# A change to a kernel

A Trainium2 kernel in Tile. Each change is traced through the code before it is run; then its result is given, and at the end why.

## The inputs

From the reference program:

~~~python
kernel_name = 'mk_xattn_ffn_d2_seqx_r4_1d46a8'
~~~

The reference program's inputs, by name, type and shape:

~~~text
x: float32 [2, 1024, 256]
ctx_1024: float32 [2, 77, 256]
fside_1x1xSxS2_0: float32 [1, 1, 1024, 77]
mask_BxSxS2_if1: int32 [2, 1024, 77]
L0_xattn_Wq: float32 [256, 256]
L0_xattn_Wk: float32 [256, 256]
L0_xattn_Wv: float32 [256, 256]
L0_xattn_Wo: float32 [256, 256]
L0_ffn_router_w: float32 [32, 256]
L0_ffn_router_bias: float32 [32]
L0_ffn_gate_w: float32 [32, 128, 256]
L0_ffn_up_w: float32 [32, 128, 256]
L0_ffn_down_w: float32 [32, 256, 128]
L0_ffn_sgate_w: float32 [512, 256]
L0_ffn_sup_w: float32 [512, 256]
L0_ffn_sdown_w: float32 [256, 512]
L1_xattn_Wq: float32 [256, 256]
L1_xattn_bq: float32 [256]
L1_xattn_Wk: float32 [256, 256]
L1_xattn_bk: float32 [256]
L1_xattn_Wv: float32 [256, 256]
L1_xattn_bv: float32 [256]
L1_xattn_Wo: float32 [256, 256]
L1_xattn_bo: float32 [256]
L1_ffn_gate_w: float32 [8, 256]
L1_ffn_gate_b: float32 [8]
L1_ffn_expert_bias: float32 [8]
L1_ffn_w1: float32 [8, 256, 1024]
L1_ffn_b1: float32 [8, 1024]
L1_ffn_w2: float32 [8, 1024, 256]
L1_ffn_b2: float32 [8, 256]
~~~

## The kernel

This version passes the check below. Parts that the changes do not touch are left out, as marked.

~~~python
from contextlib import ExitStack
import concourse.bass as bass
import concourse.bass_isa as bass_isa
import concourse.tile as tile
from concourse import mybir
from concourse.masks import make_identity
from concourse._compat import with_exitstack
F32 = mybir.dt.float32
I32 = mybir.dt.int32
BF16 = mybir.dt.bfloat16
F16 = mybir.dt.float16
AF = mybir.ActivationFunctionType
ALU = mybir.AluOpType
AX = mybir.AxisListType
PSUM = bass.MemoryType.PSUM
P = 128
D = 256
KC = D // P
B = 2
S = 1024
N = B * S
NT = N // P
TPB = S // P
NB = N // 512
H = 16
DH = D // H
HG = 8
NG = H // HG
SK = 77
RW = HG * SK
NV = (RW + P - 1) // P
E0, F0, HS0, TOPK = 32, 128, 512, 4
E1, F1 = 8, 1024
NS0 = N * TOPK // P + E0 - 1
NS1 = N // P + E1 - 1
NP = H // 2
KR = 3 * 2 * DH
VW = DH + 1
# ... lines 39 to 44 stand in the diff
EPS = 1e-5
class Step:
    def __init__(self, eng, cost, need=(), acq=(), rel=(), ev=(), lat=0.0, wait=True):
        self.eng, self.cost, self.lat, self.wait = eng, cost, lat, wait
        self.need, self.acq, self.rel, self.ev = need, acq, rel, ev
def _on(eng):
    return lambda cost, **k: Step(eng, cost, **k)
PE, ACT, DVE, POOL, SYNC = (_on(e) for e in ("pe", "act", "dve", "pool", "sync"))
HOP = 0.14
FAR = 1e9
class Plan:
    def __init__(self, caps, slack=0.0):
        self.slack = slack
        self.bufs = {k: [0.0] * n for k, n in caps.items()}
        self.events, self.free, self.chains = {}, {}, []
    def add(self, prio, gen, after=0.0):
        c = [prio, gen, after, None]
        self.advance(c)
        self.chains.append(c)
# ... lines 64 to 68 left out
    def start(self, c):
        st = c[3]
        t = max(c[2], self.free.get(st.eng, 0.0))
        for e in st.need:
# ... lines 73 to 76 left out
    def run(self):
        while True:
            self.chains = [c for c in self.chains if c[3] is not None]
            if not self.chains:
                return max(self.free.values())
            starts = [(self.start(c), c[0], n) for n, c in enumerate(self.chains)]
            first = {}
            for t, _, n in starts:
                e = self.chains[n][3].eng
                first[e] = min(t, first.get(e, FAR))
            best = {}
            for t, prio, n in starts:
                e = self.chains[n][3].eng
                if t <= first[e] + self.slack:
                    best[e] = min(best.get(e, (FAR, 0, 0.0)), (prio, n, t))
            t, n = min((b[2], b[1]) for b in best.values())
            c = self.chains[n]
            assert t < FAR, [(c[0], c[3].eng, c[3].need, c[3].acq) for c in self.chains]
            st = c[3]
            for b in st.acq:
                self.bufs[b].remove(min(self.bufs[b]))
            self.free[st.eng] = t + st.cost
            end = t + st.cost + st.lat + HOP
            for b in st.rel:
                self.bufs[b].append(end)
            for e in st.ev:
                self.events[e] = end
            c[2] = end if st.wait else t
            self.advance(c)
@with_exitstack
def tile_xattn_ffn(ctx: ExitStack, tc: tile.TileContext, t_in, out):
    nc = tc.nc
    const = ctx.enter_context(tc.tile_pool(name="const", bufs=1))
    small = ctx.enter_context(tc.tile_pool(name="small", bufs=4))
    dram = ctx.enter_context(tc.tile_pool(name="dram", bufs=1, space=bass.MemoryType.DRAM))
    hd = dram.tile([N, D + E0], F32, tag="hd", name="hd")
    hx = dram.tile([N, 2 * D], F32, tag="hx", name="hx")
    yd = dram.tile([NS0 * P, D], F32, tag="yd", name="yd")
    x = const.tile([P, NT, D], F32, tag="x", name="x")
    ctxT = const.tile([P, KC, B, SK], F32, tag="ctx", name="ctx")
    def load_x(t0, t1):
        nc.sync.dma_start(x[:, t0:t1, :], t_in["x"][:, t0:t1, :])
    ident = const.tile([P, P], F32, tag="ident", name="ident")
    make_identity(nc, ident)
    nhalf = const.tile([P, 8], F32, tag="nhalf", name="nhalf")
    nc.gpsimd.memset(nhalf, -0.5)
    hp = small.tile([P, 1], I32, tag="hp", name="hp", bufs=1)
    nc.gpsimd.iota(hp, pattern=[[0, 1]], base=0, channel_multiplier=1)
    nc.vector.tensor_scalar(hp, hp, 4, 1, ALU.arith_shift_right, ALU.bitwise_and)
    pmask = const.tile([P, 2], F32, tag="pmask", name="pmask")
    nc.vector.tensor_copy(pmask[:, 1:2], hp)
    nc.vector.tensor_scalar(pmask[:, 0:1], pmask[:, 1:2], -1.0, 1.0, ALU.mult, ALU.add)
    selk = const.tile([P, 4, 2, KR], F16, tag="selk", name="selk")
# ... lines 130 to 134 left out
    vm = const.tile([P, B * NG, VC // VW], F32, tag="vm", name="vm")
    selv = const.tile([SK, NV, P], F16, tag="selv", name="selv")
# ... lines 137 to 163 left out
        yield DVE(0.5, ev=["selv"])
# ... lines 165 to 207 left out
    def ln_begin(t0, nt):
        d = dict(t0=t0, nt=nt)
        for nm, sh in (("st", [P, nt, 6]), ("mv", [P, nt, 2]), ("v", [P, nt]), ("r0", [P, nt]), ("q", [P, nt])):
            d[nm] = small.tile(sh, F32, tag=f"ln{nm}{nt}", name="ln" + nm)
# ... lines 212 to 281 left out
        yield SYNC(0.1, lat=3.0)
# ... lines 283 to 296 left out
    def attn_prep(l, o, ap, wk, bank, tag, w, maski=None):
# ... lines 298 to 302 left out
        yield PE(2.1, acq=[tag])
# ... lines 304 to 338 left out
        yield ACT(0.5, ev=["sq"])
        k16 = wk.tile([P, 2, NG, B * SK], F16, tag="k16", name="k16", bufs=1)
        nc.scalar.activation(k16[:, 0], kT, AF.Copy, scale=sk)
        yield DVE(0.4, rel=[tag] if l == 0 else [])
# ... lines 343 to 363 left out
        yield PE(3.4, acq=[tag])
# ... lines 365 to 385 left out
        yield DVE(0.6, rel=[tag] if l == 0 else [])
# ... lines 387 to 411 left out
        yield ACT(0.6, ev=["wo"])
        nc.scalar.activation(w[:, 3], w[:, 3], AF.Copy, scale=iv)
    ATT_BUFS = dict(mm=2, sc=2, po=1, r=1, a=5, p16=3, pT=5, lnh=2, hT=2, q16=2, QS=2, oN=3, oT=3, route=2, rlnh=2, ln=4, ssg=2, h16=1)
    def attention(l, op, sli, pools, plan, add_y=None):
        work, ps_mm, ps_sc, ps_o, ps_r = pools
# ... lines 417 to 420 left out
        p16s = [work.tile([P, 2, NV * P], F16, tag=f"p16_{i}", name="p16", bufs=1) for i in range(3)]
        for p16 in p16s:
            nc.gpsimd.memset(p16[:, :, RW:], 0.0)
        turns = [0]
        def gathers(t):
            for k in range(TOPK):
                yield POOL(
                    1.04, need=[] if k else ["yd"], lat=1.8, ev=[("gx", t)] if k == TOPK - 1 else [],
                )
                nc.gpsimd.indirect_dma_start(
                    x[:, t, :], None, yd,
                    bass.IndirectOffsetOnAxis(ap=sli[:, t, k : k + 1], axis=0),
                    compute_op=ALU.add,
                )
        def block(m):
            t0 = BT * m
            for i in range(BT):
# ... lines 438 to 446 left out
                if i == 0:
                    d = ln_begin(t0, BT)
                ln_stats(d, i)
            yield from ln_roots(d)
            yield ACT(0.99, acq=["lnh"], rel=["ln"])
            h = work.tile([P, BT, D], F32, tag="lnh", name="lnh", bufs=2)
            for i in range(BT):
                ln_apply(d, i, h[:, i, :])
            yield PE(0.43, acq=["mm"], rel=["lnh"])
            pt = ps_mm.tile([P, BT, KC, P], F32, tag="mm", name="pt")
            for i in range(BT):
                for kc in range(KC):
                    nc.tensor.transpose(pt[:, i, kc, :], h[:, i, kc * P : (kc + 1) * P], ident)
            yield ACT(0.48, acq=["hT"], rel=["mm"])
            hT = work.tile([P, BT, KC, P], F32, tag="hT", name="hT", bufs=2)
            nc.scalar.copy(hT, pt)
            yield PE(1.92, acq=["mm"], rel=["hT"])
            pq = ps_mm.tile([P, NG, BW], F32, tag="mm", name="pq")
            for g in range(NG):
                for kc in range(KC):
                    nc.tensor.matmul(
                        pq[:, g, :].rearrange("p (i c) -> p i c", i=BT),
                        op["wq"][:, kc, g * P : (g + 1) * P], hT[:, :, kc, :],
# ... lines 470 to 476 left out
            yield ACT(0.57, need=["sq"], acq=["q16"])
            q16 = work.tile([P, 2, NG, BW], F16, tag="q16", name="q16", bufs=2)
            nc.scalar.activation(q16[:, 0], pq, AF.Copy, scale=op["sq"])
            yield DVE(0.66, rel=["mm"])
            nc.vector.scalar_tensor_tensor(q16[:, 1], pq, op["sq"], q16[:, 0], ALU.mult, ALU.subtract)
            c = slice(m * BW, (m + 1) * BW)
# ... lines 483 to 487 left out
            for i, hl in enumerate((0, 0, 1)):
# ... lines 489 to 491 left out
        def unit(t, g):
            u = t * NG + g
            m = t // BT
            yield PE(
                0.51, need=["KS0", "KS1", ("QS", m)] + ([("sc", u - 1)] if u else []), acq=["sc"],
                ev=[("sc", u)], rel=["QS"] if u % per == per - 1 else [],
            )
            KS, q = op["KS"], QS[m]
            sc = ps_sc.tile([P, HG, P], F32, tag="sc", name="sc")
            c = slice((t % BT) * P, (t % BT + 1) * P)
            for i in range(2):
                for j in range(2):
                    pr = 4 * g + 2 * i + j
                    nc.tensor.matmul(
                        sc[:, 2 * (2 * i + j) : 2 * (2 * i + j) + 2, :SK], q[:, pr, c],
# ... lines 507 to 509 left out
                if l == 1:
                    nc.tensor.matmul(
                        sc[:, 4 * i : 4 * i + 4, :SK], ident_b,
                        op["mask"][:, t : t + 1, :].to_broadcast([P, HG // 2, SK]),
                        start=False, stop=True,
                    )
            sck = sc[:, :, :SK]
            mx = small.tile([P, HG], F32, tag="mx", name="mx", bufs=8)
            mxb = mx[:, :, None].to_broadcast([P, HG, SK])
            if l == 0:
                yield DVE(0.71, acq=["a"], rel=["sc"])
                a = work.tile([P, HG, SK], F32, tag="a", name="a", bufs=5)
                nc.vector.scalar_tensor_tensor(
                    a, sck, op["beta"], op["bias"][:, t % TPB, None, :].to_broadcast([P, HG, SK]),
# ... lines 524 to 527 left out
                yield POOL(1.31)
                nc.gpsimd.tensor_tensor(a, a, mxb, ALU.subtract)
            else:
                yield DVE(0.71)
                nc.vector.tensor_reduce(mx, sck, AX.X, ALU.max)
                yield DVE(0.71, acq=["a"], rel=["sc"])
                a = work.tile([P, HG, SK], F32, tag="a", name="a", bufs=5)
                nc.vector.tensor_tensor(a, sck, mxb, ALU.subtract)
            yield ACT(0.7)
            nc.scalar.activation(a, a, AF.Exp, scale=1.0 if l == 0 else op["beta"])
            af = a.rearrange("p h k -> p (h k)")
            yield ACT(0.61, acq=["p16"])
# ... lines 540 to 547 stand in the diff
            yield PE(0.37, need=["VB"], acq=["po"], rel=["pT"])
            qi = (t // TPB) * NG + g
            VB = op["VB"]
            po = ps_o.tile([P, HG, VW], F32, tag="po", name="po")
            pf = po.rearrange("p h d -> p (h d)")
            order = [(j, 0, 0) for j in (0, 2, 4, 1, 3)]
            order += [(j, a, b) for j in range(NV) for a, b in ((0, 1), (1, 0))]
            for n, (j, a, b) in enumerate(order):
                r = min(P, RW - j * P)
# ... lines 557 to 565 left out
            yield DVE(
                0.2, acq=["oN"] if g == 0 else [], need=[("o", u - 1)] if g else [],
# ... lines 568 to 571 left out
            nc.vector.tensor_tensor(
                outs[t][:, g * P : (g + 1) * P].rearrange("p (h d) -> p h d", d=DH),
                po[:, :, :DH], rs[:, :, None].to_broadcast([P, HG, DH]), ALU.mult,
            )
        def output(t):
            yield PE(0.22, need=[("o", t * NG + g) for g in range(NG)], acq=["mm"], rel=["oN"])
            o = outs.pop(t)
            pt = ps_mm.tile([P, KC, P], F32, tag="mm", name="pt")
            for kc in range(KC):
                nc.tensor.transpose(pt[:, kc, :], o[:, kc * P : (kc + 1) * P], ident)
            yield ACT(0.27, acq=["oT"], rel=["mm"])
            oT = work.tile([P, KC, P], F32, tag="oT", name="oT")
            nc.scalar.copy(oT, pt)
            yield PE(1.4, need=["wo"], acq=["mm"], rel=["oT"])
            pw = ps_mm.tile([P, D], F32, tag="mm", name="pw")
            for kc in range(KC):
                nc.tensor.matmul(
                    pw, oT[:, kc, :], op["wo"][:, kc, :], start=(kc == 0), stop=False
                )
            if l == 1:
                nc.tensor.matmul(pw, ones_b[:, :P], op["bo3"], start=False, stop=False)
# ... lines 593 to 608 stand in the diff
        yield PE(0.3, acq=[tag], need=["consts"] + ([("ms", g - 1)] if g else []))
        R = ps.tile([P, nt, ne], F32, tag="mm", name="R")
        mms = [(0, ustr, mk)]
        for t in range(nt - 1):
            mms.append((
                t + 1, ones_b[:, :P],
                mask[:, t0 + t : t0 + t + 1, :].to_broadcast([P, nt - 1 - t, ne]),
            ))
        for q in range(g):
            mms.append((0, ones_b[:, :P], k["msum"][:, q, None, :].to_broadcast([P, nt, ne])))
        for n, (t, a, b) in enumerate(mms):
            nc.tensor.matmul(R[:, t:, :], a, b, start=(n == 0), stop=(n == len(mms) - 1))
        big = 0.17 if kk > 1 else 0.1
        yield DVE(big, ev=[("ms", g)])
        with nc.allow_low_precision(reason="integers up to 16"):
# ... lines 624 to 626 left out
        yield DVE(big, rel=[tag])
# ... lines 628 to 630 left out
        m = work.tile([P, nt, 8], F32, tag=f"mr{ne}", name="mr", bufs=2)
        if kk > 1:
            V = work.tile([P, nt, ne], F32, tag=f"Vr{ne}", name="Vr", bufs=2)
            nc.vector.tensor_tensor(V, mk, ebase[:, None, :].to_broadcast([P, nt, ne]), ALU.mult)
# ... lines 635 to 643 left out
        pi = work.tile([P, nt, kk], I32, tag=f"pi{ne}", name="pi", bufs=2)
# ... lines 645 to 647 left out
        yield DVE(0.08, ev=[("pf", g)])
        pf = work.tile([P, nt * kk], F16, tag=f"pf{ne}", name="pf", bufs=2)
        nc.vector.tensor_copy(pf, pi.rearrange("p t k -> p (t k)"))
        k["pf"][g] = pf
    def home(k, t0, nt, m, work):
        ts = slice(t0, t0 + nt)
# ... lines 654 to 656 left out
        nc.vector.tensor_tensor(e, mk, rev[:, None, :].to_broadcast([P, nt, E1]), ALU.mult)
# ... lines 658 to 661 left out
        j = work.tile([P, nt], I32, tag="hmj", name="hmj", bufs=2)
# ... lines 663 to 671 left out
        nc.vector.scalar_tensor_tensor(q, j, float(E1 - 1), r, ALU.add, ALU.subtract)
        yield DVE(0.08)
        nc.vector.tensor_tensor(q, q, k["go"][:, ts], ALU.mult)
        yield DVE(0.08, ev=[("at", t0)])
        nc.vector.tensor_tensor(k["at"][:, ts], q, r, ALU.add)
    def places(k, g, t0, nt):
# ... lines 678 to 681 left out
        yield DVE(size, need=[("pf", g), "consts"])
        nc.vector.tensor_tensor(
            oa, iota_e[:, :, : nt * kk], pf[g][:, None, :].to_broadcast(sh), ALU.is_equal
        )
        yield DVE(size, ev=[("oa", g)], rel=["route"])
# ... lines 687 to 691 left out
        nc.vector.tensor_tensor(oa, oa, tk[:, None, :].to_broadcast(sh), ALU.mult)
    def slots(k, ng, work, ps, tag):
        ne, kk, ns, mask = k["ne"], k["kk"], k["ns"], k["mask"]
        yield PE(0.3, acq=[tag])
        cnt = ps.tile([ne, P], F32, tag="mm", name="cnt")
# ... lines 697 to 700 left out
        yield DVE(0.2, rel=[tag])
        ci = work.tile([ne, P], I32, tag=f"ci{ne}", name="ci", bufs=1)
# ... lines 703 to 709 left out
        cb = work.tile([ne, P], BF16, tag=f"cb{ne}", name="cb", bufs=1)
        nc.vector.tensor_copy(cb, ci)
        yield PE(0.3, acq=[tag])
        po = ps.tile([P, 2, ne], F32, tag="mm", name="po")
        nc.tensor.matmul(po, cb, uu[:ne, :, :ne], start=True, stop=True)
        yield DVE(0.15, rel=[tag])
        off = work.tile([P, 2, ne], F32, tag=f"off{ne}", name="off", bufs=1)
        if kk > 1:
            nc.vector.tensor_copy(off, po)
# ... lines 719 to 724 stand in the diff
        ce = work.tile([P, ne], F32, tag=f"ce{ne}", name="ce", bufs=1)
        nc.vector.tensor_scalar(ce, off[:, 1, :], iota_p, None, ALU.is_le)
        es_ = work.tile([P, 1], F32, tag=f"es{ne}", name="es", bufs=1)
        V = work.tile([P, NT, ne], F16 if kk > 1 else F32, tag=f"V{ne}", name="V", bufs=1)
        ob_ = off[:, 0:1, :].to_broadcast([P, NT, ne])
# ... lines 730 to 739 left out
        nc.vector.tensor_scalar(es_, es_, float(ne - 1), None, ALU.min)
        yield PE(0.3, acq=[tag], ev=["pe"], wait=False)
        pe = ps.tile([1, P], F32, tag="mm", name="pe")
        nc.tensor.matmul(pe, es_, ident, start=True, stop=True)
        sf = work.tile([P, NT * kk], F16, tag=f"sf{ne}", name="sf", bufs=1)
        if kk > 1:
# ... lines 746 to 752 left out
            si = work.tile([P, NT, kk], I32, tag=f"si{ne}", name="si", bufs=1)
# ... lines 754 to 756 left out
        else:
            yield DVE(0.08)
            nc.vector.tensor_tensor(m[:, :, 1], m[:, :, 0], k["go"], ALU.mult)
            yield DVE(0.08, need=[("at", RUNS[-1][0])])
            nc.vector.tensor_tensor(sf, m[:, :, 1], k["at"], ALU.add)
        yield DVE(0.2, need=["pe"], rel=[tag], wait=False)
        nc.vector.tensor_copy(k["ei"], pe)
        parts = [
            (g, i, min(8, nt * kk)) for g, (_, nt) in enumerate(RUNS) for i in range(0, nt * kk, 8)
        ]
        for q, (g, i0, n) in enumerate(parts):
            yield DVE(ns * n * 0.00055, acq=["ob"])
            ob = k["pool"].tile([P, 2, D], F32, tag="lnh", name="ob", bufs=2)
            ob = ob.rearrange("p a d -> p (a d)").bitcast(F16)[:, : ns * n]
            ob = ob.rearrange("p (s n) -> p s n", n=n)
            c0 = RUNS[g][0] * kk + i0
            nc.vector.tensor_tensor(
                ob, iota_e[:, :ns, :n], sf[:, None, c0 : c0 + n].to_broadcast([P, ns, n]),
# ... lines 775 to 777 left out
            yield PE(0.06 * n, need=[("oa", g)], acq=[] if q else [tag], rel=["ob"], wait=last)
            if q == 0:
                mp = ps.tile([P, ns], F32, tag="mm", name="mp")
# ... lines 781 to 785 left out
        yield DVE(0.17, rel=[tag])
# ... lines 787 to 789 left out
    def slot_tiles(pool, ne, kk, ns):
        k = dict(ne=ne, kk=kk, ns=ns, pf={}, pool=pool)
        if kk > 1:
            k["sli"] = const.tile([P, NT, kk], I32, tag=f"sli{ne}", name="sli")
        else:
            k["go"] = pool.tile([P, NT], F32, tag="go", name="go")
            k["at"] = pool.tile([P, NT], F32, tag="at", name="at")
# ... lines 797 to 802 stand in the diff
        k["oa"] = [
            pool.tile([P, P, nt * kk], F16, tag=f"oa{ne}_{g}", name="oa")
            for g, (_, nt) in enumerate(RUNS)
        ]
        return k
    def shared_weights(o, wk, wsh, wr):
# ... lines 809 to 816 left out
        yield POOL(0.5)
        nc.gpsimd.partition_all_reduce(m[:, 1, :], m[:, 0, :], P, bass_isa.ReduceOp.absmax)
        sc, inv = yield from pow2(m[:, 1, :], pers, "wss", 2.0 ** -60)
# ... lines 820 to 824 left out
        sh, ih = yield from pow2(gu, pers, "shs", 2.0 ** -60)
# ... lines 826 to 832 left out
        yield DVE(0.3, ev=["wr"])
# ... lines 834 to 837 left out
        nc.vector.tensor_scalar(rf[0], wr, sc[:, 3:4], None, ALU.mult)
        nc.vector.scalar_tensor_tensor(rf[1], wr, sc[:, 3:4], rf[0], ALU.mult, ALU.subtract)
        for i in range(3):
            for c in (slice(0, 512), slice(512, 1024)):
                yield ACT(0.6)
                nc.scalar.activation(wsh[:, i, c], wsh[:, i, c], AF.Copy, scale=sc[:, i : i + 1])
                yield ACT(0.5)
                nc.scalar.copy(w16[:, 0, i, c], wsh[:, i, c])
                yield POOL(1.1, ev=["w16"] if i == 2 and c.start else [])
                nc.gpsimd.tensor_tensor(
                    w16[:, 1, i, c], wsh[:, i, c], w16[:, 0, i, c], ALU.subtract
                )
    HL = ((0, 0), (0, 1), (1, 0))
    def turned(h, ps):
        pt = ps.tile([P, 2, D], F32, tag="mm", name="pt")
# ... lines 853 to 858 left out
    def ln_steps(t0, nt):
        for i in range(nt):
            yield DVE(0.34, need=[("x", t0 + i)], acq=[] if i else ["route"])
# ... lines 862 to 864 left out
        yield from ln_roots(d)
        return d
    def route0(k, t0, nt, hT, work, ps, tag, late):
        o, sc, G, m8, mask = k["sw"], k["sc"], k["G"], k["m8"], k["mask"]
        d = yield from ln_steps(t0, nt)
        for i in range(0, nt, 2):
# ... lines 871 to 876 left out
            yield PE(0.43, acq=[tag], rel=["rlnh"])
            pt = turned(h, ps)
            yield ACT(0.57)
            hi = hT[:, i : i + 2, 0].rearrange("p i c n -> p i (c n)")
            nc.scalar.activation(hi, pt, AF.Copy, scale=2.0 ** 11)
            yield DVE(0.66, rel=[tag], ev=[("hT", t0 // 4)] if i + 2 == nt else [])
            nc.vector.scalar_tensor_tensor(
                hT[:, i : i + 2, 1].rearrange("p i c n -> p i (c n)"), pt, 2.0 ** 11, hi,
                ALU.mult, ALU.subtract,
            )
        yield PE(0.7, need=["wr"], acq=[tag])
        pl = ps.tile([P, nt, E0], F32, tag="mm", name="pl")
        for i in range(nt):
            for n, (a, b) in enumerate(HL):
                for kc in range(KC):
                    nc.tensor.matmul(
                        pl[:, i, :], hT[:, i, a, kc, :], o["wr"][:, b, kc, :],
# ... lines 894 to 896 left out
        ts = slice(t0, t0 + nt)
        yield DVE(0.26, rel=[tag])
        s = work.tile(sh, F32, tag="rs", name="rs", bufs=2)
        nc.vector.scalar_tensor_tensor(
            s, pl, o["il"], o["rb"][:, None, :].to_broadcast(sh), ALU.mult, ALU.add
# ... lines 902 to 906 left out
        nc.vector.tensor_tensor(s, s, m[:, :, None].to_broadcast(sh), ALU.subtract)
# ... lines 908 to 915 left out
        p = sc[:, ts, :E0]
        nc.vector.tensor_tensor(p, s, sm[:, :, None].to_broadcast(sh), ALU.mult)
        yield DVE(0.1 * nt)
        mx = work.tile([P, nt, 8], F32, tag="mx8", name="mx8", bufs=2)
        for i in range(nt):
            nc.vector.max(mx[:, i, :], sc[:, t0 + i, :E0])
# ... lines 922 to 925 left out
        for i in range(nt):
            nc.vector.match_replace(left[:, i, :], m8[:, t0 + i, :], sc[:, t0 + i, :], -8.0)
        yield DVE(0.14)
        nc.vector.tensor_scalar(mask[:, ts, :], left[:, :, :E0], -7.0, None, ALU.is_lt)
    def gates0(k, g, t0, nt):
        ts = slice(t0, t0 + nt)
        yield DVE(0.09, need=[("ms", g)])
# ... lines 933 to 939 left out
        nc.vector.tensor_tensor(
            k["G"][:, ts, :], k["sc"][:, ts, :E0], sm[:, :, None].to_broadcast([P, nt, E0]), ALU.mult
# ... lines 942 to 944 left out
    NHC = HS0 // P
    def shared_products(o, hT, i, c, dst):
        for q, (a, b) in enumerate(HL):
            for kc in range(KC):
                nc.tensor.matmul(
                    dst.rearrange("p (t n) -> p t n", t=4),
                    o["w"][:, b, i, kc * HS0 + c * P : kc * HS0 + (c + 1) * P],
                    hT[:, :, a, kc, :],
                    start=(q == 0 and kc == 0), stop=(q == 2 and kc == KC - 1),
# ... lines 954 to 962 stand in the diff
    def shared_rest(o, hT, sg, wk, ps, tag, bank, done, nm):
        ups = {}
        def hidden(c, pg, g):
            if pg is not None:
                yield ACT(0.6, rel=[bank], acq=["ssg"])
                g = wk.tile([P, 512], F32, tag="ssg", name="ssg", bufs=2)
                nc.scalar.activation(g, pg, AF.Silu, scale=o["ig"])
            yield DVE(0.66, need=[("up", nm, c)], rel=[bank])
            nc.vector.scalar_tensor_tensor(g, ups.pop(c), o["cu"], g, ALU.mult, ALU.mult)
            yield ACT(0.52)
            nc.scalar.copy(h16[:, 0, c, :], g)
            yield DVE(0.6, rel=["ssg"] if pg is not None else [], ev=[("h", nm, c)])
            nc.vector.tensor_tensor(h16[:, 1, c, :], g, h16[:, 0, c, :], ALU.subtract)
        for c in range(NHC):
            pg = None
            if sg is None:
                yield PE(1.28, acq=[bank], need=[("hT", nm), "w16"])
                pg = ps.tile([P, 512], F32, tag=tag, name="pg")
                shared_products(o, hT, 0, c, pg)
            yield hidden(c, pg, None if sg is None else sg[:, c, :])
            yield PE(
                1.28, acq=[bank] if c else [bank, "h16"], need=[] if sg is None else [nm],
                ev=[("up", nm, c)],
            )
            ups[c] = ps.tile([P, 512], F32, tag=tag, name="pu")
# ... lines 988 to 1008 stand in the diff
            t = slice(t0 + i, t0 + i + 2)
            nc.vector.scalar_tensor_tensor(
# ... lines 1011 to 1016 stand in the diff
        ps_u = es.enter_context(tc.tile_pool(name="f0_u", bufs=2, space=PSUM))
        ps_e = es.enter_context(tc.tile_pool(name="f0_e", bufs=1, space=PSUM))
        ps_o = es.enter_context(tc.tile_pool(name="f0_o", bufs=2, space=PSUM))
        st = {}
        def take(s):
            hs = work.tile([P, D + E0], F32, tag="hs", name="hs", bufs=7)
            nc.gpsimd.indirect_dma_start(
                hs, None, hd, bass.IndirectOffsetOnAxis(ap=k["gi"][:, s : s + 1], axis=0),
            )
            st[s] = dict(h=hs)
        def turn(s):
            pt = ps_t.tile([P, KC, P], F32, tag="pt", name="pt")
            for kc in range(KC):
                nc.tensor.transpose(pt[:, kc, :], st[s]["h"][:, kc * P : (kc + 1) * P], ident)
            hT = work.tile([P, KC, P], F32, tag="hsT", name="hsT")
            nc.vector.tensor_copy(hT, pt)
            st[s]["hT"] = hT
        def up(s):
            e = regs[s]
            pu = ps_u.tile([P, 2, F0], F32, tag="pu", name="pu")
            for kc in range(KC):
                nc.tensor.matmul(
                    pu, st[s]["hT"][:, kc, :], w0[:, bass.ds(e, 1), kc * D : (kc + 1) * D],
                    start=(kc == 0), stop=(kc == KC - 1),
                )
            sg = work.tile([P, F0], F32, tag="sg", name="sg")
            nc.scalar.activation(sg, pu[:, 0, :], AF.Silu)
            he = work.tile([P, F0], F32, tag="he", name="he")
            nc.vector.tensor_tensor(he, sg, pu[:, 1, :], ALU.mult)
            st[s]["he"] = he
        def mid(s):
            pt = ps_e.tile([P, P], F32, tag="pe", name="pe")
            nc.tensor.transpose(pt, st[s]["he"], ident)
            heT = work.tile([P, P], F32, tag="heT", name="heT")
            nc.vector.tensor_copy(heT, pt)
            st[s]["heT"] = heT
        def down(s):
            e = regs[s]
            po = ps_o.tile([P, D], F32, tag="po", name="po")
            nc.tensor.matmul(
                po, st[s]["heT"], w0[:, bass.ds(e, 1), 2 * D : 3 * D], start=True, stop=True
            )
            y = work.tile([P, D], F32, tag="y", name="y")
            gate = st[s]["h"][:, D:][:, bass.ds(regs_a[s], 1)]
            nc.scalar.activation(y, po, AF.Copy, scale=gate)
            nc.sync.dma_start(yd[s * P : (s + 1) * P, :], y)
# ... lines 1063 to 1070 stand in the diff
                    skip_runtime_bounds_check_because="a count of at most 31 experts",
# ... lines 1072 to 1095 stand in the diff
        nc.sync.dma_start(rows_of(hx[:, D:], t0, nt), x[:, t0 : t0 + nt, :])
        hT = work.tile([P, nt, D], F32, tag="hTr", name="hTr", bufs=2)
        for i in range(0, nt, 2):
            yield (DVE if late else ACT)(0.65 if late else 0.99, acq=["rlnh"])
            h = work.tile([P, 2, D], F32, tag="lnh", name="lnh", bufs=2)
# ... lines 1101 to 1104 left out
            yield PE(0.43, acq=[tag], rel=["rlnh"])
            pt = turned(h, ps)
            yield ACT(0.48, rel=[tag])
            nc.scalar.copy(hT[:, i : i + 2, :], pt)
        yield PE(0.22 * nt * KC, acq=[tag])
        pl = ps.tile([P, nt, E1], F32, tag="mm", name="pl")
        for i in range(nt):
            for kc in range(KC):
                nc.tensor.matmul(
                    pl[:, i, :], hT[:, i, kc * P : (kc + 1) * P], wr1[:, kc, :],
# ... lines 1115 to 1117 left out
        yield DVE(0.1, rel=[tag])
        s = work.tile([P, nt, E1], F32, tag="gl", name="gl", bufs=2)
        nc.vector.tensor_tensor(s, pl, gb1[:, None, :].to_broadcast([P, nt, E1]), ALU.add)
        yield DVE(0.1)
        nc.vector.tensor_tensor(s, s, eb1[:, None, :].to_broadcast(sh), ALU.add)
# ... lines 1123 to 1126 left out
        nc.vector.tensor_tensor(s, s, m[:, :, None].to_broadcast(sh), ALU.is_equal)
        yield DVE(0.1)
        nc.vector.tensor_tensor(s, s, rev[:, None, :].to_broadcast(sh), ALU.mult)
# ... lines 1130 to 1133 left out
        nc.vector.tensor_tensor(
            k["mask"][:, t0 : t0 + nt, :], s, cm[:, :, None].to_broadcast(sh), ALU.is_equal
        )
    def experts1(k, pools, es):
        nf = F1 // P
        st, ev = {}, {}
        def weights(s):
            wp = pools[s % WB]
            w = wp.tile([P, 2 * 2048 + nf], F32, tag="w1", name="w1")
            b2 = wp.tile([P, D], F32, tag="b2", name="b2")
# ... lines 1144 to 1150 stand in the diff
            nc.sync.dma_start(b2, b2s.partition_broadcast(P))
        def take(s):
            hs = work.tile([P, 2 * D], F32, tag="hs", name="hs", bufs=5)
            nc.gpsimd.indirect_dma_start(
                hs, None, hx, bass.IndirectOffsetOnAxis(ap=k["gi"][:, s : s + 1], axis=0),
            )
            st.setdefault(s, {})["h"] = hs
        def turn(s):
            u = st[s]
            pt = ps_t.tile([P, KC, P], F32, tag="pt", name="pt")
            for kc in range(KC):
                nc.tensor.transpose(pt[:, kc, :], u["h"][:, kc * P : (kc + 1) * P], ident)
            hT = work.tile([P, KC, P], F32, tag="hsT", name="hsT")
            nc.vector.tensor_copy(hT, pt)
            xb = work.tile([P, D], F32, tag="xb", name="xb")
            nc.gpsimd.tensor_tensor(xb, u["h"][:, D:], u["b2"], ALU.add)
            u.update(xb=xb, hT=hT)
        def up(s):
            u = st[s]
            w, hT = u["w"], u["hT"]
            h1 = work.tile([P, nf, P], F32, tag="h1", name="h1")
            for f in range(nf):
                ph = ps_h.tile([P, P], F32, tag="ph", name="ph")
                for kc in range(KC):
                    nc.tensor.matmul(
                        ph, w[:, kc * F1 + f * P : kc * F1 + (f + 1) * P], hT[:, kc, :],
                        start=(kc == 0), stop=(kc == KC - 1),
                    )
                b = w[:, 2048 + f : 2049 + f]
                if f % 2:
                    nc.vector.tensor_scalar(h1[:, f, :], ph, b, 0.0, ALU.add, ALU.max)
                else:
                    nc.scalar.activation(h1[:, f, :], ph, AF.Relu, bias=b)
            u["h1"] = h1
        def down(s):
            u = st.pop(s)
            po = ps_o.tile([P, D], F32, tag="po", name="po")
            for f in range(nf):
                nc.tensor.matmul(
                    po, u["h1"][:, f, :], u["w"][:, 2048 + nf + f * D : 2048 + nf + (f + 1) * D],
                    start=(f == 0), stop=(f == nf - 1),
                )
            y = work.tile([P, D], F32, tag="y", name="y")
            nc.vector.tensor_tensor(y, po, u["xb"], ALU.add)
            nc.gpsimd.indirect_dma_start(
                out, bass.IndirectOffsetOnAxis(ap=k["so"][:, s : s + 1], axis=0), y, None,
                bounds_check=N - 1, oob_is_err=False,
            )
        for s in range(WB):
            yield from weights(s)
            yield
        work = es.enter_context(tc.tile_pool(name="f1s", bufs=2))
# ... lines 1203 to 1205 left out
        for s in range(3):
            take(s)
        r = nc.values_load_multi_w_load_instructions(
            k["ei"][0:1, E1:NS1], min_val=0, max_val=E1 - 1, engines=[mybir.EngineType.SP],
            skip_runtime_bounds_check_because="a count of at most 7 experts",
        )[1]
        ev.update({E1 + i: r[i] for i in range(NS1 - E1)})
        so = const.tile([P, NS1], F32, tag="sof", name="sof")
        nc.vector.tensor_scalar(so, k["tok"], 0.0, float(N + 1), ALU.is_equal, ALU.mult)
# ... lines 1215 to 1233 stand in the diff
            es.enter_context(tc.tile_pool(name=f"at{l}_mm", bufs=2, space=PSUM)),
            es.enter_context(tc.tile_pool(name=f"at{l}_sc", bufs=2, space=PSUM)),
            es.enter_context(tc.tile_pool(name=f"at{l}_o", bufs=1, space=PSUM)),
            es.enter_context(tc.tile_pool(name=f"at{l}_r", bufs=1, space=PSUM)),
        )
    def chain(*gens):
        for g in gens:
            yield from g
    ctx.enter_context(tc.manual_schedule())
    pers = ctx.enter_context(tc.tile_pool(name="pers", bufs=1))
    hTb = pers.tile([P, NT - 4 * NSD, 2, KC, P], F16, tag="hTb", name="hTb")
    es_d, es_w = ExitStack(), ExitStack()
    dp = es_d.enter_context(tc.tile_pool(name="dsp", bufs=1))
    k0 = slot_tiles(dp, E0, TOPK, NS0)
    k0["sc"] = dp.tile([P, NT, E0 + 4], F32, tag="sc", name="sc")
    k0["m8"] = dp.tile([P, NT, 8], F32, tag="m8r", name="m8r")
    for i in range(4):
        nc.gpsimd.memset(k0["sc"][:, :, E0 + i : E0 + i + 1], -2.0 - i)
        nc.gpsimd.memset(k0["m8"][:, :, 4 + i : 5 + i], -2.0 - i)
    k0["G"] = dp.tile([P, NT, E0], F32, tag="G", name="G")
    hTa = dp.tile([P, 4 * NSD, 2, KC, P], F16, tag="hTa", name="hTa")
    def hTs(t0, nt):
        if t0 < 4 * NSD:
            return hTa[:, t0 : t0 + nt]
        return hTb[:, t0 - 4 * NSD : t0 - 4 * NSD + nt]
    with ExitStack() as es:
        ap = es.enter_context(tc.tile_pool(name="at0c", bufs=1))
        pools = attn_pools(es, 0)
        w = ap.tile([P, 4, KC, D], F32, tag="w_att", name="w_att0")
        wl = lambda q, c: q.dma_start(w[:, c], t_in["attn_w0"][:, c])
        load_x(0, BT)
# ... lines 1265 to 1268 left out
        load_x(BT, 2 * BT)
        fside = ap.tile([P, TPB, SK], F32, tag="fside", name="fside")
        nc.scalar.dma_start(fside, t_in["fside"])
        load_x(2 * BT, 4 * BT)
        wl(nc.scalar, 3)
        load_x(4 * BT, NT)
# ... lines 1275 to 1280 left out
        bq = load([P, NG], t_in["bqr"], "bq")
        bk = load([P, NG], t_in["bkr"], "bk")
# ... lines 1283 to 1287 left out
        plan = Plan(ATT_BUFS)
        for m in range(NT // BT):
            plan.events["xin", m] = 3.0 + 1.5 * m
        def bank(shape):
            t = pools[2].tile([P, HG, P], F32, tag="sc", name="prep")
# ... lines 1293 to 1299 left out
        plan.add(-30, attn_prep(0, op0, ap, ap, bank, "sc", w), 5.2)
        plan.add(-25, value_constants())
        plan.add(-25, attn_prep_v(0, op0, ap, ap, bank, "sc", w), 7.0)
# ... lines 1303 to 1305 left out
        plan.add(18, shared_rest(sw, hTs(0, 4), None, ap, pools[4], "mm", "r", add_x(0, "r"), 0))
        plan.add(20, chain(three_rows(t_in["bq"], ap, "bq3", op1), three_rows(t_in["bo"], ap, "bo3", op1)), 30.0)
        attention(0, op0, None, pools, plan)
        for g, (t0, nt) in enumerate(RUNS[:-1]):
            plan.add(7 * g + 10, chain(
                route0(k0, t0, nt, hTs(t0, nt), dp, pools[4], "r", False),
                rank(k0, g, t0, nt, dp, pools[4], "r"), gates0(k0, g, t0, nt),
# ... lines 1313 to 1315 left out
        plan.run()
    w0p = es_w.enter_context(tc.tile_pool(name="f0w", bufs=1, side="right"))
    w0 = w0p.tile([P, E0, 3 * D], F32, tag="w0", name="w0")
    def load_w0(first):
        for q in range(first, 16, 2):
            e = slice(2 * q, 2 * q + 2)
            yield ACT(0.1, lat=4.2)
            nc.scalar.dma_start(w0[:, e, :], t_in["w_exp0"][:, e, :])
    with ExitStack() as es:
        wk = es.enter_context(tc.tile_pool(name="sh", bufs=1))
        ps = es.enter_context(tc.tile_pool(name="d_mm", bufs=3, space=PSUM))
        pss = es.enter_context(tc.tile_pool(name="d_s", bufs=4, space=PSUM))
        plan = Plan(dict(mm=3, s=4, ob=2, ssg=2, h16=1, route=2, rlnh=2))
# ... lines 1329 to 1338 left out
        plan.add(0, chain(
            route0(k0, t0, nt, hTs(t0, nt), dp, ps, "mm", True),
            rank(k0, g, t0, nt, dp, ps, "mm"), slots(k0, len(RUNS), wk, ps, "mm"),
# ... lines 1342 to 1347 left out
        for n in range(1, NSD):
            plan.events["hT", n] = 0.0
# ... lines 1350 to 1352 left out
        plan.run()
    es_d.close()
    with ExitStack() as es:
        ap = es.enter_context(tc.tile_pool(name="at1c", bufs=1))
        w = ap.tile([P, 4, KC, D], F32, tag="w_att", name="w_att1")
        with ExitStack() as e2:
            wk = e2.enter_context(tc.tile_pool(name="ap1", bufs=1))
            ps = e2.enter_context(tc.tile_pool(name="ap1_ps", bufs=1, space=PSUM))
            maski = wk.tile([P, NT, SK], I32, tag="maski", name="maski")
            def bank(shape):
                return ps.tile(shape, F32, tag="mm", name="prep")
            prep = chain(
                attn_prep(1, op1, ap, wk, bank, "mm", w, maski),
                attn_prep_v(1, op1, ap, wk, bank, "mm", w),
# ... lines 1367 to 1375 left out
        dp = es_w.enter_context(tc.tile_pool(name="f1d", bufs=1, side="right"))
        k1 = slot_tiles(dp, E1, 1, NS1)
# ... lines 1378 to 1380 left out
        with ExitStack() as e2:
            wk = e2.enter_context(tc.tile_pool(name="sh1", bufs=1))
            pools = attn_pools(e2, 1)
            sg = [wk.tile([P, NHC, 512], F32, tag=f"sg{n}", name="sg") for n in range(NB - NSD)]
            ysh = {}
            def keep_y(n):
                def done(i, py):
                    yield ACT(0.57, acq=[] if i else ["ysh"], rel=["r"], ev=[("y", n)] if i else [])
                    if i == 0:
                        ysh[n] = wk.tile([P, 4, D], F32, tag="ysh", name="ysh", bufs=3)
                    nc.scalar.activation(ysh[n][:, i : i + 2, :], py, AF.Copy, scale=k0["sw"]["iy"])
                return done
            def add_y(t):
                nc.vector.tensor_tensor(x[:, t, :], x[:, t, :], ysh[t // 4][:, t % 4, :], ALU.add)
            plan = Plan(dict(ATT_BUFS, ysh=3, h16=1))
            def first_weights(n):
# ... lines 1397 to 1416 stand in the diff
            plan.run()
    for i in range(1, WB):
        wps.append(es_f.enter_context(tc.tile_pool(name=f"f1w{i}", bufs=1)))
    with ExitStack() as e2:
        ps = e2.enter_context(tc.tile_pool(name="g_mm", bufs=4, space=PSUM))
        g = len(RUNS) - 1
        t0, nt = RUNS[g]
        plan = Plan(dict(mm=4, ob=2, route=1, rlnh=2))
        for e in ["consts", ("ms", g - 1)] + [("x", t) for t in range(NT)] + [("oa", i) for i in range(g)]:
            plan.events[e] = 0.0
        plan.add(0, chain(
            route1(k1, t0, nt, dp, ps, "mm", True), rank(k1, g, t0, nt, dp, ps, "mm"),
# ... lines 1429 to 1435 stand in the diff
    es_f.close()
    es_w.close()
def _layout(i):
    import numpy as np
    i = {k: np.asarray(v) for k, v in i.items()}
# ... lines 1441 to 1458 left out
    gu = np.stack([experts_in(i[f"L0_ffn_{c}_w"]).reshape(P, E0, KC, F0) for c in ("gate", "up")], axis=3)
# ... lines 1460 to 1463 left out
    a["bqr"] = i["L1_xattn_bq"].reshape(NG, P).T
    a["bkr"] = i["L1_xattn_bk"].reshape(NG, P).T
# ... lines 1466 to 1471 left out
    w1 = i["L1_ffn_w1"].reshape(E1, KC, P, F1).transpose(2, 0, 1, 3).reshape(P, E1, 2048)
# ... lines 1473 to 1477 left out
def kernel(**inputs):
    import concourse.bacc as _bacc
    import concourse.tile as _tile
    from concourse import mybir as _mybir
    from concourse.bass_utils import run_bass_kernel_spmd as _run
# ... lines 1483 to 1494 left out
~~~

## The check

Each version is built for the chip and then run in the instruction-level simulator with its race detector on. The run must end, and the outputs must be finite and agree with the reference within bounds. A version can fail by a data race, a semaphore race, a deadlock, NaN or inf, wrong values, a read of memory that it has not written, or a refusal by the build. The simulator fills memory that was never written with NaN and refuses most reads of bytes that still belong to an earlier tile. Tile gives a tile its slot at its first write; tiles of one tag take their slots in the order in which the code first writes them, while other ready work may be reordered; a deadlock over slots is found when the kernel is built. The race detector takes semaphore waits and drains, with what follows from them, as order. Queue order serves between TensorE's matmuls and transposes, except in the row-tile case below; on another engine it does not order a compute instruction's write after an earlier compute instruction's read, whatever the distance. It also counts as data races, when nothing orders them, two engines on one PSUM bank and 32-partition quadrant, reads included; two matmuls from different row tiles of one tiling mode into one bank and quadrant; and two Pool instructions in which different Q7 cores both read or both write the same 16 partitions, the cores being counted from each operand's start partition. A wait on an engine's compute instruction covers its earlier compute instructions. Most reads of SBUF or PSUM bytes last written under another tensor's name are refused, padding included.

## Change 1, to the kernel above

~~~diff
--- before.py
+++ after.py
@@ -39,6 +39,7 @@
 VSEG = [(0, 3, 0), (1, 3, 3 * VW), (3, 3, 6 * VW), (4, 3, 9 * VW), (6, 2, 12 * VW)]
 VC = 14 * VW
 RUNS = [(0, 4), (4, 4), (8, 4), (12, 4)]
+NU0, NU1 = 82, 21
 NSD = 2
 WB = 3
 BT = 2
@@ -540,8 +541,11 @@
             p16 = p16s[turns[0] % 3]
             turns[0] += 1
             nc.scalar.copy(p16[:, 0, :RW], af)
-            yield POOL(1.31, rel=["a"])
-            nc.gpsimd.tensor_tensor(p16[:, 1, :RW], af, p16[:, 0, :RW], ALU.subtract)
+            dve = l == 1 and u % 4 == 0
+            yield DVE(0.71, rel=["a"]) if dve else POOL(1.31, rel=["a"])
+            (nc.vector if dve else nc.gpsimd).tensor_tensor(
+                p16[:, 1, :RW], af, p16[:, 0, :RW], ALU.subtract
+            )
             yield SYNC(0.1, lat=2.6, acq=["pT"], rel=["p16"])
             pT = work.tile([P, 2 * NV, P], F16, tag="pT", name="pT", bufs=5)
             nc.sync.dma_start_transpose(pT, p16.rearrange("p a c -> p (a c)"))
@@ -593,16 +597,16 @@
             nc.tensor.matmul(pw, ident, x[:, t, :], start=False, stop=True)
             yield ACT(0.27, rel=["mm"], ev=[("x", t)])
             nc.scalar.copy(x[:, t, :], pw)
-        ahead = 8
+        ahead = 12 if l else 8
         if l == 1:
             for t in range(NT):
-                plan.add(NG * (t - t % BT) - ahead - 4, gathers(t))
+                plan.add(NG * (t - t % BT) - ahead, gathers(t))
         for m in range(NT // BT):
             plan.add(per * m - ahead, block(m))
         for t in range(NT):
             for g in range(NG):
                 plan.add(t * NG + g, unit(t, g))
-            plan.add(t * NG + (6 if l == 0 else 3), output(t))
+            plan.add(t * NG + (6 if l == 0 else 2), output(t))
     def rank(k, g, t0, nt, work, ps, tag):
         ne, kk, mask = k["ne"], k["kk"], k["mask"]
         mk = mask[:, t0 : t0 + nt, :]
@@ -719,6 +723,8 @@
         else:
             nc.vector.tensor_copy(off[:, 0, :], po[:, 0, :])
             nc.vector.tensor_scalar(off[:, 1, :], po[:, 1, :], float(ne), None, ALU.add)
+        yield DVE(0.07)
+        nc.vector.tensor_copy(k["nu"], off[0:1, 1, ne - 1 : ne])
         Vm = k["Vm"]
         m = work.tile([P, NT, 8], F32, tag=f"m8{ne}", name="m8", bufs=1)
         yield DVE(0.75 if kk > 1 else 0.3)
@@ -797,6 +803,7 @@
         k["tok"] = const.tile([P, ns], F32, tag=f"tok{ne}", name="tok")
         k["gi"] = const.tile([P, ns], I32, tag=f"gi{ne}", name="gi")
         k["ei"] = const.tile([1, P], I32, tag=f"ei{ne}", name="ei")
+        k["nu"] = const.tile([1, 1], I32, tag=f"nu{ne}", name="nu")
         k["mask"] = pool.tile([P, NT, ne], BF16, tag=f"mask{ne}", name="mask")
         k["msum"] = pool.tile([P, len(RUNS), ne], BF16, tag=f"msum{ne}", name="msum")
         k["Vm"] = pool.tile([P, NT, ne], F32, tag=f"Vm{ne}", name="Vm")
@@ -954,9 +961,10 @@
                 )
     def shared_gate(o, hT, sg, ps, tag, nm):
         for c in range(0, NHC, 2):
-            yield PE(2.56, acq=[tag])
-            pg = ps.tile([P, 2, 512], F32, tag=tag, name="pg")
             for a in range(2):
+                yield PE(1.28, acq=[] if a else [tag])
+                if a == 0:
+                    pg = ps.tile([P, 2, 512], F32, tag=tag, name="pg")
                 shared_products(o, hT, 0, c + a, pg[:, a, :])
             yield ACT(1.0, rel=[tag], ev=[nm] if c + 2 == NHC else [])
             nc.scalar.activation(sg[:, c : c + 2, :], pg, AF.Silu, scale=o["ig"])
@@ -988,21 +996,23 @@
             shared_products(o, hT, 1, c, ups[c])
             if c == 0:
                 h16 = wk.tile([P, 2, NHC, 512], F16, tag="h16", name="h16", bufs=1)
-        for i in range(0, 4, 2):
+        for i in range(4):
             yield PE(
-                2.6, need=[("h", nm, c) for c in range(NHC)], acq=[bank],
-                rel=["h16"] if i else [],
-            )
-            py = ps.tile([P, 2, D], F32, tag=tag, name="py")
-            for a in range(2):
-                for q, (u, v) in enumerate(HL):
-                    for c in range(NHC):
-                        nc.tensor.matmul(
-                            py[:, a, :], h16[:, u, c, (i + a) * P : (i + a + 1) * P],
-                            o["w"][:, v, 2, c * D : (c + 1) * D],
-                            start=(q == 0 and c == 0), stop=(q == 2 and c == NHC - 1),
-                        )
-            yield from done(i, py)
+                1.3, need=[] if i else [("h", nm, c) for c in range(NHC)], acq=[] if i % 2 else [bank],
+                rel=["h16"] if i == 3 else [],
+            )
+            if i % 2 == 0:
+                py = ps.tile([P, 2, D], F32, tag=tag, name="py")
+            for q, (u, v) in enumerate(HL):
+                for c in range(NHC):
+                    nc.tensor.matmul(
+                        py[:, i % 2, :], h16[:, u, c, i * P : (i + 1) * P],
+                        o["w"][:, v, 2, c * D : (c + 1) * D],
+                        start=(q == 0 and c == 0), stop=(q == 2 and c == NHC - 1),
+                    )
+            if i % 2 == 0:
+                continue
+            yield from done(i - 1, py)
     def add_x(t0, bank):
         def done(i, py):
             yield DVE(0.66, rel=[bank])
@@ -1011,6 +1021,10 @@
                 x[:, t, :], py, k0["sw"]["iy"], x[:, t, :], ALU.mult, ALU.add
             )
         return done
+    def slots_used(k, ns):
+        return nc.values_load_multi_w_load_instructions(
+            k["nu"], min_val=0, max_val=ns, skip_runtime_bounds_check_because="a count of slots",
+        )[1][0]
     def experts0(k, w0, es, hook):
         work = es.enter_context(tc.tile_pool(name="f0s", bufs=3))
         ps_t = es.enter_context(tc.tile_pool(name="f0_t", bufs=2, space=PSUM))
@@ -1063,8 +1077,8 @@
             del st[s]
         regs, regs_a = {}, {}
         RB = 8
-        def get_regs(s):
-            n = min(RB, NS0 - s)
+        def get_regs(s, end):
+            n = min(RB, end - s)
             for r, e in ((regs, mybir.EngineType.PE), (regs_a, mybir.EngineType.Activation)):
                 v = nc.values_load_multi_w_load_instructions(
                     k["ei"][0:1, s : s + n], min_val=0, max_val=E0 - 1, engines=[e],
@@ -1072,24 +1086,34 @@
                 )[1]
                 for i in range(n):
                     r[s + i] = v[i]
-        for s in range(4):
-            take(s)
-        get_regs(0)
-        turn(0)
-        for s in range(NS0 + 2):
-            if s % RB == RB // 2 and s + RB // 2 < NS0:
-                get_regs(s + RB // 2)
-            if s + 4 < NS0:
-                take(s + 4)
-            if s + 1 < NS0:
-                turn(s + 1)
-            if s < NS0:
-                up(s)
-            hook(s)
-            if 0 <= s - 1 < NS0:
-                mid(s - 1)
-            if 0 <= s - 2 < NS0:
-                down(s - 2)
+        def run(first, end, hook):
+            for s in range(first, first + 4):
+                take(s)
+            get_regs(first, end)
+            turn(first)
+            for s in range(first, end + 2):
+                if (s - first) % RB == RB // 2 and s + RB // 2 < end:
+                    get_regs(s + RB // 2, end)
+                if s + 4 < end:
+                    take(s + 4)
+                if s + 1 < end:
+                    turn(s + 1)
+                if s < end:
+                    up(s)
+                hook(s)
+                if first <= s - 1 < end:
+                    mid(s - 1)
+                if first <= s - 2 < end:
+                    down(s - 2)
+        zero = work.tile([P, D], F32, tag="zero", name="zero", bufs=1)
+        nc.gpsimd.memset(zero, 0.0)
+        nc.sync.dma_start(
+            yd[NU0 * P :, :].rearrange("(s p) d -> p s d", p=P),
+            zero[:, None, :].to_broadcast([P, NS0 - NU0, D]),
+        )
+        run(0, NU0, hook)
+        with tc.If(slots_used(k, NS0) > NU0):
+            run(NU0, NS0, lambda s: None)
     def route1(k, t0, nt, work, ps, tag, late):
         d = yield from ln_steps(t0, nt)
         yield SYNC(0.1, wait=False)
@@ -1144,7 +1168,7 @@
             st.setdefault(s, {}).update(w=w, b2=b2)
             e = s if s < E1 else ev[s]
             src, n = t_in["w_exp1"], 2048 + nf
-            for c in (slice(0, n), slice(n, n + 2048)):
+            for c in (slice(0, 1024), slice(1024, n), slice(n, n + 1024), slice(n + 1024, n + 2048)):
                 nc.sync.dma_start(w[:, c], src[:, e, c] if s < E1 else src[:, bass.ds(e, 1), c])
                 yield
             b2s = t_in["b2"][s : s + 1, :] if s < E1 else t_in["b2"][bass.ds(e, 1), :]
@@ -1215,19 +1239,28 @@
         nc.vector.tensor_tensor(so, so, k["tok"], ALU.add)
         k["so"] = const.tile([P, NS1], I32, tag="soi", name="soi")
         nc.vector.tensor_scalar(k["so"], so, -1.0, None, ALU.add)
-        turn(0)
-        for s in range(NS1 + 1):
-            if s + 3 < NS1:
-                take(s + 3)
-            if s < NS1:
-                up(s)
-            if s + 1 < NS1:
-                turn(s + 1)
-            if s >= 1:
-                down(s - 1)
-                if s - 1 + WB < NS1:
-                    for _ in weights(s - 1 + WB):
-                        pass
+        def run(first, end):
+            turn(first)
+            for s in range(first, end + 1):
+                if s + 3 < end:
+                    take(s + 3)
+                if s < end:
+                    up(s)
+                if s + 1 < end:
+                    turn(s + 1)
+                if s > first:
+                    down(s - 1)
+                    if s - 1 + WB < end:
+                        for _ in weights(s - 1 + WB):
+                            pass
+        run(0, NU1)
+        with tc.If(slots_used(k, NS1) > NU1):
+            for s in range(NU1, min(NU1 + WB, NS1)):
+                for _ in weights(s):
+                    pass
+            for s in range(NU1, min(NU1 + 3, NS1)):
+                take(s)
+            run(NU1, NS1)
     def attn_pools(es, l):
         return (
             es.enter_context(tc.tile_pool(name=f"at{l}", bufs=3)),
@@ -1397,20 +1430,20 @@
                 for _ in range(n):
                     yield SYNC(0.1, lat=3.0)
                     next(slots1)
-            plan.add(200, first_weights(3), 60.0)
+            plan.add(200, first_weights(5), 35.0)
             for e in ("KS0", "KS1", "VB", "sq", "wo", "consts"):
                 plan.events[e] = 0.0
             plan.events["yd"] = 3.0
             attention(1, op1, k0["sli"], pools, plan, add_y)
             for n in range(NSD, NB):
                 o, hT = k0["sw"], hTs(4 * n, 4)
-                plan.add(-40 + n, shared_gate(o, hT, sg[n - NSD], pools[2], "sc", ("sg", n)))
+                plan.add(-10 + n, shared_gate(o, hT, sg[n - NSD], pools[2], "sc", ("sg", n)))
                 plan.add(
-                    8 * n - 14,
+                    16 * (n - 2) - 2,
                     shared_rest(o, hT, sg[n - NSD], wk, pools[4], "mm", "r", keep_y(n), ("sg", n)),
                 )
             for g, (t0, nt) in enumerate(RUNS[:-1]):
-                plan.add(8 * g + 10, chain(
+                plan.add(7 * g + 6, chain(
                     route1(k1, t0, nt, dp, pools[4], "r", False),
                     rank(k1, g, t0, nt, dp, pools[4], "r"), places(k1, g, t0, nt),
                 ))
@@ -1429,7 +1462,7 @@
             slots(k1, len(RUNS), dp, ps, "mm"),
         ))
         plan.add(1, places(k1, g, t0, nt))
-        plan.add(2, first_weights(3 * (WB - 1)))
+        plan.add(2, first_weights(5 * (WB - 1)))
         plan.run()
     for _ in slots1:
         pass
~~~

### Trace

1. Hunks in order.
- Constants `NU0, NU1 = 82, 21`.
- `unit`: the low-half subtract goes to DVE for `l == 1 and u % 4 == 0`; it touches `p16`, `af` and tag `a`.
- `attention`: priorities of gathers, blocks and `output` in the plan.
- `slots`: new copy `off[0:1, 1, ne-1:ne]` into `k["nu"]`, a new [1,1] I32 const tile.
- `shared_gate`: the PE step is split in two, over `pg` (2 banks).
- `shared_rest`: the `py` step is split in two, with `h16` released at i == 3.
- `slots_used`: loads `nu` into registers.
- `experts0`: `run(first, end, hook)`, a zero fill of `yd` from row 82*128, and a `tc.If`.
- `weights`: four weight DMAs per slot instead of two.
- `experts1`: `run` plus `tc.If`.
- Plans: `first_weights` counts 3→5 and 3*(WB-1)→5*(WB-1), and new priorities.

2. Sizes. NS0 = 2048*4/128 + 31 = 95 and NS1 = 16 + 7 = 23. So 82 < 95 and 21 < 23; the tails hold 13 and 2 slots.

3. Is `nu` the slot count? `ce` tests `off[:, 1, :]` `is_le` `iota_p`, so row 1 holds the ends of the experts' slot ranges, and the last end is the total. For kk == 1, `float(ne)` is added, which makes 8 plus the extra slots. The copy stands after the if/else that writes `off` in both branches, so the source is written. It is one SBUF float to one SBUF int32 on DVE, integer valued, and at most 95 or 23. `nu` is written before `slots_used` reads it, because each `slots` chain belongs to a plan run before its experts' `run`. Legal and ordered by Tile.

4. Layer 0 loop, first trips. `run(0, 82)`: takes 0..3, `get_regs(0, 82)` loads 0..7, `turn(0)`. At s = 4, `get_regs(8, 82)`. Middle: s = 44 loads 48..55. Last: s = 76 loads 80 and 81 with n = min(8, 2). At s = 78, s+4 = 82 is not taken; s = 81 runs `up(81)`; s = 83 runs `down(81)`. Every `st` entry has take, turn, up, mid and down. No index is missing.

5. Tail. `run(82, 95)`: takes 82..85 and registers 82..89; at s = 86, (86-82) % 8 == 4 loads 90..94 with n = 5. The last trip, s = 96, does `down(94)`. Complete. `hook` is now called 84 times rather than 97; its body and any draining of `prep` are in left-out lines, so nothing is concluded from them.

6. `yd` rows when the block is skipped. The zero DMA covers rows 82*128 to the end: destination viewed as [128, 13, 256], source `zero[:, None, :]` broadcast to the same shape. The source repeats and the destination names each element once, which the Trainium skill's DMA page allows. `zero` is memset on Pool before the DMA, a dependency Tile tracks. The tail's own `yd` writes overlap the zero DMA in DRAM; both go through the tracked tile, so the later waits. `gathers` index only assigned slots, all below `nu`. Nothing unwritten is read.

7. Layer 1. Takes 0..2 stand before. `run(0, 21)`: s = 0 takes 3, up 0, turn 1. At s = 1, down 0 and `weights(3)`. At s = 18, `weights(20)` is the last; s = 21 does `down(20)`. Tail: weights for range(21, min(24, 23)) = 21, 22 into pools 0 and 1, takes 21 and 22, then `run(21, 23)` with `turn(21)`; `if s > first` keeps `down(20)` from repeating. `turn` needs `u["b2"]` and `u["h"]`, both set. The `ev` registers cover 8..22. Skipped slots hold no token, so their output rows would have been dropped by `N + 1` anyway. Complete.

8. Generator counts. `weights` now yields after each of four DMAs, then the outer loop's `yield` after b2: five per slot. `first_weights(5)` stops exactly after slot 0, when only one pool exists; 5*2 = 10 cover slots 1 and 2 after the other pools are appended. Chunks: nf = 8, n = 2056, giving 0–1024, 1024–2056, 2056–3080, 3080–4104 of a 4104-wide tile. No gap and no overlap.

9. `shared_gate`. `pg` is created after the first yield at a == 0, written in halves of one bank each, and read by ACT after both. Can another chain's `sc` tile take the held slot? The acquire is counted at a == 0 and released at ACT, so only the other slot is taken meanwhile, and slots come from a free pool. It closes.

10. `shared_rest`. i = 0 acquires the bank and fills `py[:, 0]`; i = 1 fills `py[:, 1]` and calls `done(0, py)`; i = 3 calls `done(2, py)`. Both groups share a bank, but the first is finished before the second's start flag clears bits, and clearing keeps data (the Trainium skill, PSUM page). The last `h16` read is at i = 3, matching its release.

11. DVE subtract. Both inputs are in SBUF from partition 0, output fp16 as on Pool; legal, and Tile places the waits.

12. The rotation `p16s[turns[0] % 3]` is riskier: the plan counts three buffers, but the code picks by turn. With some units on DVE, unit 4 may release before unit 3, still queued on Pool. Say units 2, 3 and 4 hold three slots, and unit 4 emits its transpose first; unit 5 would then take unit 2's slot before unit 2's subtract is emitted, and Tile would order the wrong overwrite faithfully. Does the plan reach this? Unit 4's release lies about 0.14 + 0.71 + 0.14 + 0.1 + 2.6 + 0.14 = 3.8 after its copy, and ACT spaces copies by at least 1.31. Unit 2 would need a Pool wait above roughly 5, and unit 3 (overwritten by unit 6) roughly 3.7.

13. Pool queueing. A gather costs 1.04, and its chain then waits 1.8 + 0.14. Two chains of one priority leave a gap of 0.9 after 2.08, and with slack 0 a ready unit goes in there. Gather pairs of lower priority left over could close the gap, but they are ready from time 3.0 and lead by 12. A wait of 2 is ordinary, one of 5 not. Possible, not shown.

14. The conditional blocks. Tile allows `tc.If` and treats it as a unit; tiles taken inside come from pools whose earlier tiles have all their accessors traced before it. Registers come from `nu` on the engines. How `manual_schedule` treats `If` is not printed.

15. Weighing. Counts, slots, yields and DRAM coverage all close. The remaining danger is the `p16` turn order in step 12, which would give wrong values, with the builder's handling of `If` behind it. The riskiest new access is the gather over `yd` with the tail skipped, closed because the gathers index only assigned slots, all below `nu`. The forecast is a pass.

Verdict before the run: it passes the check (chance of passing: 69 in 100).

### Result

The version passed the check.

## Why change 1 passed

A near version deadlocked:

~~~text
DeadlockException: Deadlock detected!
Tile w1_9272 (needed by I-9274, InstDMACopy from kernel.py::1172) is waiting for a slot of tag 'w1' (without tag= or offset=, a tile's tag is its name) of pool 'f1w2' (bufs=1); all of that tag's slots are held by w1_9251.
If the tiles on a line above must be live at the same time, raise bufs= for their tag or give some of them another tag.
  line 1524, in kernel: with _tile.TileContext(nc) as tc:
~~~

From that version to this one:

~~~diff
--- before.py
+++ after.py
@@ -40,5 +40,5 @@
 VC = 14 * VW
 RUNS = [(0, 4), (4, 4), (8, 4), (12, 4)]
-NU0, NU1 = 60, 12
+NU0, NU1 = 82, 21
 NSD = 2
 WB = 3
@@ -1256,5 +1256,5 @@
         run(0, NU1)
         with tc.If(slots_used(k, NS1) > NU1):
-            for s in range(NU1, NS1):
+            for s in range(NU1, min(NU1 + WB, NS1)):
                 for _ in weights(s):
                     pass
~~~

The place most easily broken is the tail of `experts1`. Each expert-slot's weights come from `wps`-style pools chosen by `wp = pools[s % WB]` with WB = 3, and the message gives `bufs=1` for pool `f1w2`. So at most three slots' weights can be live. The prefetch `for s in range(NU1, min(NU1 + WB, NS1))` keeps to that: with NU1 = 21 and NS1 = 23 it loads slots 21 and 22 into pools 0 and 1, and `run(NU1, NS1)` loads no more, since `s - 1 + WB < end` fails.

The near version had NU1 = 12 and `range(NU1, NS1)`, which is slots 12 to 22, eleven loads before any `up` or `down` of the tail. Slots 12, 13 and 14 fill pools 0, 1 and 2; slot 15 needs pool 0 again while slot 12's readers come later in the code. The message shows that kind of wait, in pool `f1w2`: `w1_9272` waits for the slot held by `w1_9251`. Likely these are slots 17 and 14; the message names no slots. Either edit alone removes the excess: with NU1 = 21 the old range would also hold only two slots (not run). The rule, that a slot frees only after its tile's traced accessors, comes from the Tile description and the message.

On a chip. No chip run of this version is shown, and a pass in the simulator leaves that open.

The trace in hindsight. The forecast was right. Step 7 decided it: it counts `range(21, min(24, 23))` as slots 21 and 22 in pools 0 and 1, and step 8 counts five yields per slot; both recount correctly. Step 7 never asks what an uncapped range would do, so the cap's purpose goes unnamed.

Step 12 is not settled as a mechanism: its rotation doubt rests on guessed queueing, and the pass shows only that this schedule gave no wrong values. Step 14 rested on unprinted `manual_schedule` handling; the pass settles that this `tc.If` builds. Step 5's hook calls and step 3's filling of `off` for both branches agree with the printed lines. One statement in step 12 is false: ACT does not space the copies by at least 1.31. That is a unit's whole ACT cost, 0.7 for the exponential and 0.61 for the copy, but a copy is ready only `HOP` after its own exponential, so the plan can put another unit's exponential first and then two copies 0.61 apart. The waits of roughly 5 and 3.7 that step 12 derives are therefore not lower bounds.

To carry over. When a loop is split and its second part gets its own prefetch, count the tiles that the prefetch makes live per pool and tag before the first release, against `bufs`.
